# A change to a kernel

A Trainium2 kernel in raw Bass. Each change is traced through the code before it is run; then its result is given, and at the end why.

## The inputs

From the reference program:

~~~python
kernel_name = 'mk_xattn_ffn_d4_seqx_r8_2e6fd9'
~~~

The reference program's inputs, by name, type and shape:

~~~text
x: float32 [16, 128, 128]
ctx_1024: float32 [16, 128, 128]
mask_BxS2_bk0: bool [16, 128]
L0_xattn_wq: float32 [128, 128]
L0_xattn_bq: float32 [128]
L0_xattn_wk: float32 [128, 128]
L0_xattn_bk: float32 [128]
L0_xattn_wv: float32 [128, 128]
L0_xattn_bv: float32 [128]
L0_xattn_wo: float32 [128, 128]
L0_xattn_bo: float32 [128]
L0_ffn_w_r1: float32 [128, 32]
L0_ffn_b_r1: float32 [32]
L0_ffn_w_r2: float32 [32, 8]
L0_ffn_b_r2: float32 [8]
L0_ffn_w_h1: float32 [128, 32]
L0_ffn_b_h1: float32 [32]
L0_ffn_w_h2: float32 [32, 1]
L0_ffn_b_h2: float32 [1]
L0_ffn_expert_w1: float32 [8, 256, 64]
L0_ffn_expert_b1: float32 [8, 64]
L0_ffn_expert_w2: float32 [8, 64, 384]
L0_ffn_expert_b2: float32 [8, 384]
L0_ffn_w_s1: float32 [256, 64]
L0_ffn_b_s1: float32 [64]
L0_ffn_w_s2: float32 [64, 384]
L0_ffn_b_s2: float32 [384]
L0_ffn_shared_weight: float32 []
L0_ffn_w_f1: float32 [128, 256]
L0_ffn_b_f1: float32 [256]
L0_ffn_w_f2: float32 [256, 128]
L0_ffn_b_f2: float32 [128]
L0_ffn_integration_weight: float32 [128]
L0_ffn_mu: float32 [128]
L1_xattn_Wq: float32 [128, 128]
L1_xattn_bq: float32 [128]
L1_xattn_Wk: float32 [128, 128]
L1_xattn_bk: float32 [128]
L1_xattn_Wv: float32 [128, 128]
L1_xattn_bv: float32 [128]
L1_xattn_Wo: float32 [128, 128]
L1_xattn_bo: float32 [128]
L1_xattn_w1: float32 [64, 3]
L1_xattn_b1: float32 [64]
L1_xattn_w2: float32 [64, 64]
L1_xattn_b2: float32 [64]
L1_xattn_w3: float32 [1, 64]
L1_xattn_b3: float32 [1]
L1_ffn_router_w: float32 [128, 14]
L1_ffn_w1: float32 [14, 128, 256]
L1_ffn_b1: float32 [14, 256]
L1_ffn_w2: float32 [14, 256, 128]
L1_ffn_b2: float32 [14, 128]
L2_xattn_Wq1: float32 [128, 128]
L2_xattn_Wk1: float32 [128, 128]
L2_xattn_Wv1: float32 [128, 128]
L2_xattn_Wq2: float32 [128, 128]
L2_xattn_Wk2: float32 [128, 128]
L2_xattn_Wv2: float32 [128, 128]
L2_xattn_fc1_w: float32 [128, 128]
L2_xattn_fc1_b: float32 [128]
L2_xattn_fc2_w: float32 [128, 128]
L2_xattn_fc2_b: float32 [128]
L2_xattn_ln1_g: float32 [128]
L2_xattn_ln1_b: float32 [128]
L2_xattn_ln2_g: float32 [128]
L2_xattn_ln2_b: float32 [128]
L2_xattn_ln3_g: float32 [128]
L2_xattn_ln3_b: float32 [128]
L2_ffn_w_q: float32 [2048, 128]
L2_ffn_keys: float32 [8, 32, 2, 128]
L2_ffn_expert_down: float32 [1024, 128]
L2_ffn_expert_up: float32 [1024, 128]
L2_ffn_norm_w: float32 [128]
L3_xattn_Wq: float32 [128, 128]
L3_xattn_Wk: float32 [128, 128]
L3_xattn_Wv: float32 [128, 128]
L3_xattn_Wo: float32 [128, 128]
L3_xattn_bo: float32 [128]
L3_ffn_weight: float32 [128, 128]
L3_ffn_gate_w: float32 [8, 128]
L3_ffn_lora_U: float32 [8, 16, 128]
L3_ffn_lora_V: float32 [8, 128, 16]
~~~

## The kernel

This version passes the check below. Parts that the changes do not touch are left out, as marked.

~~~python
import concourse.bass as bass
from concourse import mybir
from contextlib import ExitStack, contextmanager
import math
F32 = mybir.dt.float32
BF16 = mybir.dt.bfloat16
U8 = mybir.dt.uint8
U32 = mybir.dt.uint32
ALU = mybir.AluOpType
ACT = mybir.ActivationFunctionType
AX = mybir.AxisListType
B, S, D = 16, 128, 128
NH, HD = 16, 8
P = 128
# ... lines 15 to 20 left out
SCORE_SCALE = float(HD) ** -0.5
MASKED = 100000.0
NEG = -1.0e30
LN_EPS, RMS_EPS = 1e-5, 1e-6
LOG_T_MIN, LOG_T_MAX = math.log(0.1), math.log(10.0)
CH = 512
NCH = B * S // CH
# ... lines 28 to 30 left out
    def new_semaphore(name):
        taken.append(nc.alloc_semaphore(name=name))
        return taken[-1]
# ... lines 34 to 44 left out
        self.banks, self.filled, self.freed = banks, filled, freed
    def bank(self, name):
        return self.banks[self.place[name][0]]
# ... lines 48 to 50 left out
    def wait_free(self, pe, name, i):
        k, value = self._value(name, i)
        pe.wait_ge(self.freed[k], value)
    def fill(self, ins, name):
        ins.then_inc(self.filled[self.place[name][0]], 1)
    def wait_filled(self, eng, name, i):
        k, value = self._value(name, i)
        eng.wait_ge(self.filled[k], value)
    def free(self, ins, name):
        ins.then_inc(self.freed[self.place[name][0]], 1)
    def wait_freed(self, eng, name, i):
        k, value = self._value(name, i)
        eng.wait_ge(self.freed[k], value + 1)
class Chain:
    def __init__(self, eng, sem, per_pass):
        self.eng, self.sem, self.per_pass = eng, sem, per_pass
        self.i, self.n = 0, 0
    def begin(self, i):
        self.i, self.n = i, 0
# ... lines 70 to 73 left out
    def end(self):
        assert self.n == self.per_pass, (self.n, self.per_pass)
def layernorm(nc, m, tag, rms_gain=None, keep=None):
    x, xnT, identity = m["x"], m["xnT"], m["identity"]
    with cleared_semaphores(nc) as new_semaphore, ExitStack() as ctx:
        def sb(name, shape):
            return ctx.enter_context(nc.sbuf_tensor(f"{tag}_{name}", shape, F32))
        def sem(name):
            return new_semaphore(f"{tag}_{name}")
        stats = sb("stats", [P, B, 6])
        mean_var = sb("mean_var", [P, B, 2])
        var_eps, square = sb("var_eps", [P, B]), sb("square", [P, B])
        rstd = sb("rstd", [P, B])
# ... lines 87 to 93 left out
        pool_step = sem("pool_step")
        rstd_made = sem("rstd_made")
# ... lines 96 to 156 left out
    x, xnT, ctxT, identity = m["x"], m["xnT"], m["ctxT"], m["identity"]
    PAIRS, KINDS, AHEAD = 2, 4, 5
    with cleared_semaphores(nc) as new_semaphore, ExitStack() as ctx:
        def sb(name, shape):
            return ctx.enter_context(nc.sbuf_tensor(f"{tag}_{name}", shape, F32))
        def ps(name, shape):
            return ctx.enter_context(nc.psum_tensor(f"{tag}_{name}", shape, F32))
        def sem(name):
            return new_semaphore(f"{tag}_{name}")
        q_all, k_heads = sb("q_all", [P, B, T, S]), sb("k_heads", [P, B, T, J, S])
        neg_max = [sb(f"neg_max{r}", [P, P]) for r in range(2)]
        probs = [sb(f"probs{r}", [P, G, J, T, S]) for r in range(2)]
# ... lines 169 to 227 left out
            def project(n):
                i, kind = n // KINDS, n % KINDS
                if n >= KINDS:
                    pe.wait_ge(stored, n)
                elif n >= 2:
                    pe.wait_ge(stored, n - 1)
                weights, source = (w["wk"], ctxT) if kind < T else (w["wq"], xnT)
                mm(projection_bank(n)[:, :, :], weights[:, kind % T, :], source[:, 4 * i:4 * i + 4, :],
                   start=True, stop=True).then_inc(projected, 1)
# ... lines 237 to 271 left out
            def flip(b):
                pe.wait_ge(max_taken, 2 * b + 2)
                if b >= 2:
                    pe.wait_ge(v_stored, b - 1)
                if b == 0:
                    pe.wait_ge(stored, KINDS)
                nc.tensor.transpose(side_ps[:, 0, :], neg_max[b % 2][:, :], identity[:, :]).then_inc(max_flipped, 1)
# ... lines 279 to 403 left out
            def add(c):
                dve.wait_ge(bo_added, c // 4 + 1)
                dve.wait_ge(out_made, c + 1)
                V.tensor_tensor(x[:, c, :], x[:, c, :], o_ps[c % 2][:, 1, :], ALU.add).then_inc(added, 1)
# ... lines 408 to 424 left out
        def sb(name, shape):
            m[name] = ctx.enter_context(nc.sbuf_tensor(f"{tag}_{name}", shape, F32))
# ... lines 427 to 437 left out
    x, xnT, ctxT, identity = m["x"], m["xnT"], m["ctxT"], m["identity"]
# ... lines 439 to 441 left out
        def sb(name, shape):
            return ctx.enter_context(nc.sbuf_tensor(f"{tag}_{name}", shape, F32))
        def ps(name, shape):
            return ctx.enter_context(nc.psum_tensor(f"{tag}_{name}", shape, F32))
        def sem(name):
            return new_semaphore(f"{tag}_{name}")
        neg_max = [sb(f"neg_max{r}", [P, P]) for r in range(2)]
        exps = [sb(f"exps{r}", [P, G, J, T, S]) for r in range(2)]
        squares = [sb(f"squares{r}", [P, G, J, T, S]) for r in range(2)]
        sums = sb("sums", [P, S])
# ... lines 452 to 526 left out
            def flip(b):
                pe.wait_ge(max_taken, 2 * b + 2)
                if b:
                    pe.wait_ge(q_shifted, b)
                else:
                    pe.wait_ge(stored, KINDS)
                nc.tensor.transpose(side_ps[:, 0, :], neg_max[b % 2][:, :], identity[:, :]).then_inc(max_flipped, 1)
# ... lines 534 to 630 left out
        def sb(name, shape):
            return ctx.enter_context(nc.sbuf_tensor(f"{tag}_{name}", shape, F32))
        def ps(name, shape):
            return ctx.enter_context(nc.psum_tensor(f"{tag}_{name}", shape, F32))
# ... lines 635 to 640 left out
        own = sb("own", [P, B, T, HT])
# ... lines 642 to 649 left out
            def product(out, weights, terms, **group):
                return nc.tensor.matmul(out, weights, terms, **(group or dict(start=True, stop=True)))
# ... lines 652 to 710 left out
def attend_tempered(nc, m, w, tag, meanwhile):
    x, ctxT, identity, q_all, k_heads = m["x"], m["ctxT"], m["identity"], m["q_all"], m["k_heads"]
    with cleared_semaphores(nc) as new_semaphore, ExitStack() as ctx:
        def sb(name, shape):
            return ctx.enter_context(nc.sbuf_tensor(f"{tag}_{name}", shape, F32))
        def ps(name, shape):
            return ctx.enter_context(nc.psum_tensor(f"{tag}_{name}", shape, F32))
        def sem(name):
            return new_semaphore(f"{tag}_{name}")
        probs = [sb(f"probs{r}", [P, G, J, T, S]) for r in range(2)]
# ... lines 721 to 724 left out
        scores = [ps(f"scores{k}", [P, 2, J, T, S]) for k in range(2)]
# ... lines 726 to 860 left out
            def add(c):
                dve.wait_ge(bo_added, c // 4 + 1)
                dve.wait_ge(out_made, c + 1)
                V.tensor_tensor(x[:, c, :], x[:, c, :], out_ps[:, 0, :], ALU.add).then_inc(added, 1)
# ... lines 865 to 878 left out
def refine_experts(nc, m, w, tag, meanwhile):
    E, PAIRS, ITERS, DT = 8, 4, 2, 0.1
    ALPHA, BETA, GATE = range(3)
# ... lines 882 to 911 left out
    x, xnT, identity = m["x"], m["xnT"], m["identity"]
# ... lines 913 to 915 left out
    def steps():
        for n, (it, c) in enumerate(CONTROLS):
            for g, (r, part) in enumerate(PARTS[it]):
                yield n, it, c, g, r, part
    with cleared_semaphores(nc) as new_semaphore, ExitStack() as ctx:
        def sb(name, shape, dt=F32):
            return ctx.enter_context(nc.sbuf_tensor(f"{tag}_{name}", shape, dt))
        def sem(name):
            return new_semaphore(f"{tag}_{name}")
        def ps(name):
            return ctx.enter_context(nc.psum_tensor(f"{tag}_{name}", [P, CH], F32))
        def pair(name, shape, dt=F32):
# ... lines 928 to 951 left out
        work = Banks(names, [ps(f"work{k}") for k in range(2)],
                     [sem(f"work_filled{k}") for k in range(2)], [sem(f"work_freed{k}") for k in range(2)])
# ... lines 954 to 959 left out
        logs_made, act_step, dve_step = sem("logs_made"), sem("act_step"), sem("dve_step")
# ... lines 961 to 996 left out
            def mm(out, lhs, rhs, start=True, stop=True):
                return nc.tensor.matmul(out, lhs, rhs, start=start, stop=stop)
# ... lines 999 to 1173 left out
        def _(dve):
            V = nc.vector
            pre, own = Chain(dve, sw_ready, 0), Chain(dve, dve_step, 0)
            TT, TS, STT = V.tensor_tensor, V.tensor_scalar, V.scalar_tensor_tensor
# ... lines 1178 to 1344 left out
def top1_experts(nc, m, w, tag, meanwhile):
# ... lines 1346 to 1348 left out
    LAG, RING = 2, 5
    W1, W2, B1, B2 = 0, F2 * P, 2 * F2 * P, 2 * F2 * P + F2
    x, xnT, identity = m["x"], m["xnT"], m["identity"]
    with cleared_semaphores(nc) as new_semaphore, ExitStack() as ctx:
        def sb(name, shape, dt=F32):
            return ctx.enter_context(nc.sbuf_tensor(f"{tag}_{name}", shape, dt))
        def sem(name):
            return new_semaphore(f"{tag}_{name}")
        def ps(name, shape):
            return ctx.enter_context(nc.psum_tensor(f"{tag}_{name}", shape, F32))
        rows = sb("rows", [P, B, D])
        layernorm(nc, m, tag + "_ln", keep=rows)
        best, below, exps = sb("best", [P, B]), sb("below", [P, B, E]), sb("exps", [P, B, E])
        rank, first = sb("rank", [P, B, E]), sb("first", [P, B])
        hot, running = sb("hot", [P, E, B]), sb("running", [P, E, B])
        in_row, steps, tiles, ends = sb("in_row", [P, E]), sb("over", [P, E, B]), sb("tiles", [P, E]), sb("ends", [P, E])
# ... lines 1365 to 1368 left out
        sorted_sb, y_sb = sb("sorted", [P, NT, D]), sb("y", [P, NT, D])
        xs = [sb(f"xs{k}", [P, GT, P]) for k in range(2)]
# ... lines 1371 to 1381 left out
        turned, xs_stored, hidden_made, gelu_made = [sem(n) for n in ("turned", "xs_stored", "hidden_made", "gelu_made")]
# ... lines 1383 to 1385 left out
        dve_step = sem("dve_step")
# ... lines 1387 to 1463 left out
        def _(act):
            A = nc.scalar
            act.wait_ge(below_made, 1)
            A.activation(exps[:, :, :], below[:, :, :], ACT.Exp).then_inc(exps_made, 1)
            for j in range(NT):
# ... lines 1469 to 1471 left out
                for f in range(F2):
                    A.activation(hidden[j % 4][:, f, :], hidden_ps[j % 2][:, f, :], ACT.Gelu,
                                 bias=held[j % RING][:, B1 + f:B1 + f + 1]).then_inc(gelu_made, 1)
        @block.vector
        def _(dve):
# ... lines 1477 to 1492 left out
            V.tensor_reduce(in_row[:, :], hot[:, :, :], AX.X, ALU.add).then_inc(in_row_made, 1)
# ... lines 1494 to 1507 left out
            own(V.tensor_tensor(past[:, :, :], m["iota128"][:, 0:NT].unsqueeze(2).broadcast_to([P, NT, E]),
                                ends[:, :].unsqueeze(1).broadcast_to([P, NT, E]), ALU.is_ge))
# ... lines 1510 to 1515 left out
            def store_turned(g):
                dve.wait_ge(turned, g + 1)
# ... lines 1518 to 1520 left out
                V.tensor_copy(xs[g % 2][:, 0:n, :], turn_ps[g % 2][:, 0:n, :]).then_inc(xs_stored, 1)
            store_turned(0)
            for j in range(NT + LAG):
                if j < NT and j % GT == 1 and j // GT + 1 < NG:
                    store_turned(j // GT + 1)
                if j >= LAG:
                    dve.wait_ge(y_made, j - LAG + 1)
                    V.tensor_tensor(y_sb[:, j - LAG, :], y_ps[(j - LAG) % 2][:, :],
                                    held[(j - LAG) % RING][:, B2:B2 + D], ALU.add).then_inc(y_stored, 1)
# ... lines 1530 to 1533 left out
def gated_lora(nc, m, w, tag, meanwhile):
    E, R = 8, 16
    x, xnT, identity = m["x"], m["xnT"], m["identity"]
    layernorm(nc, m, tag + "_ln")
    with cleared_semaphores(nc) as new_semaphore, ExitStack() as ctx:
        def sb(name, shape):
            return ctx.enter_context(nc.sbuf_tensor(f"{tag}_{name}", shape, F32))
        def ps(name, shape):
            return ctx.enter_context(nc.psum_tensor(f"{tag}_{name}_ps", shape, F32))
        neg_top, total, inv = sb("neg_top", [P, B]), sb("total", [P, B]), sb("inv", [P, B])
# ... lines 1544 to 1547 left out
        flip_ps, out_ps = ps("flip", [P, 4, S]), [ps(f"out{k}", [P, 4, S]) for k in range(2)]
        gated, projected, below_made, exps_made, step = \
            [new_semaphore(f"{tag}_{n}") for n in ("gated", "projected", "below_made", "exps_made", "step")]
        low_made, flipped, flip_stored, out_made, added = \
            [new_semaphore(f"{tag}_{n}") for n in ("low_made", "flipped", "flip_stored", "out_made", "added")]
# ... lines 1553 to 1557 left out
        def _(pe):
# ... lines 1559 to 1566 left out
            for i in range(NCH):
# ... lines 1568 to 1570 left out
                for q in range(4):
                    ins = nc.tensor.transpose(flip_ps[:, q, :], low[i][:, q].rearrange("p e r -> p (e r)"),
                                              identity[:, :])
# ... lines 1574 to 1577 left out
                for q in range(4):
                    o = out_ps[i % 2][:, q, :]
                    mm(o, xnT[:, 4 * i + q, :], w["weight"][:, :], start=True, stop=False)
# ... lines 1581 to 1583 left out
        def _(act):
            act.wait_ge(below_made, 1)
            nc.scalar.activation(exps[:, :, :], below[:, :, :], ACT.Exp).then_inc(exps_made, 1)
            for i in range(NCH):
                act.wait_ge(flipped, i + 1)
                nc.scalar.copy(low_t[i][:, :, :], flip_ps[:, :, :]).then_inc(flip_stored, 1)
        @block.vector
        def _(dve):
            V = nc.vector
            chain = Chain(dve, step, 0)
            def add(i):
                dve.wait_ge(out_made, i + 1)
                xs = x[:, 4 * i:4 * i + 4, :]
                V.tensor_tensor(xs, xs, out_ps[i % 2][:, :, :], ALU.add).then_inc(added, 1)
            def each_gate(row):
                return row[:, :].unsqueeze(2).broadcast_to([P, B, E])
            dve.wait_ge(gated, 1)
            chain(V.tensor_reduce(neg_top[:, :], gate_ps[:, :, 0:E], AX.X, ALU.max, negate=True))
            V.tensor_tensor(below[:, :, :], gate_ps[:, :, 0:E], each_gate(neg_top), ALU.add).then_inc(below_made, 1)
            dve.wait_ge(exps_made, 1)
            chain(V.tensor_reduce(total[:, :], exps[:, :, :], AX.X, ALU.add))
            chain(V.reciprocal(inv[:, :], total[:, :]))
            chain(V.scalar_tensor_tensor(gate[:, :, :], exps[:, :, :], 1.0 / R, each_gate(inv), ALU.mult, ALU.mult))
            for i in range(NCH):
                dve.wait_ge(projected, i + 1)
                V.tensor_tensor(low[i].rearrange("p q e r -> p (q e) r"),
                                low_ps[i].rearrange("p q (e r) -> p (q e) r", r=R),
                                gate[:, 4 * i:4 * i + 4, :].rearrange("p q e -> p (q e)").unsqueeze(2)
                                .broadcast_to([P, 4 * E, R]), ALU.mult).then_inc(low_made, 1)
            for i in range(NCH):
                add(i)
class Stream:
# ... lines 1616 to 1832 stand in the diff
    FAR = 1.0e30
    x, xnT, identity = m["x"], m["xnT"], m["identity"]
    layernorm(nc, m, tag + "_ln", rms_gain=w["norm_w"])
    with cleared_semaphores(nc) as new_semaphore, ExitStack() as ctx:
        def sb(name, shape):
            return ctx.enter_context(nc.sbuf_tensor(f"{tag}_{name}_sb", shape, F32))
        def sem(name):
            return new_semaphore(f"{tag}_{name}")
        def ps(name, shape):
            return ctx.enter_context(nc.psum_tensor(f"{tag}_{name}", shape, F32))
# ... lines 1843 to 1852 left out
        hid = [sb(f"hid{r}", [P, K, GB, K]) for r in range(2)]
        second_sim = [sb(f"second_sim{r}", [P, H, K]) for r in range(2)]
        fold, others, top = carve([H, 2, K]), carve([H, K]), carve([H, 2, 8])
        pairs, best, least = carve([H, 28]), carve([H, 8]), carve([H, 1])
        out_t = carve([GB, S])
        sim_ps = [ps(f"sim_ps{r}", [P, H, 2, K]) for r in range(2)]
        work_ps = [ps(f"work_ps{r}", [P, 4, S]) for r in range(WORK)]
        given_ps = ps("given_ps", [P, 8, 4, K])
# ... lines 1861 to 1866 left out
        work_filled, work_freed = [sem(f"work_filled{k}") for k in range(WORK)], [sem(f"work_freed{k}") for k in range(WORK)]
        dve_step, pool_step = sem("dve_step"), sem("pool_step")
        def chunks(i):
            if i < 2 or (i - 2) // GB + 1 >= NCH:
                return []
            return [((i - 2) // GB + 1, 2 * ((i - 2) % GB) + c) for c in range(2)]
        def out_group(i):
            return (i - GB - 1) // GB if i > GB and (i - GB - 1) % GB == 0 and (i - GB - 1) // GB < NCH else None
        ROUNDS = range(B + 4)
        uses = [("fold", 0, 0)] + [("hid", 0, c) for c in range(KK)]
# ... lines 1877 to 1889 left out
        def bank(use):
            return work_ps[place[use] % WORK]
        def wait_free(eng, use):
            n = place[use]
            if n >= WORK:
                eng.wait_ge(work_freed[n % WORK], n // WORK)
        def fill(ins, use):
            ins.then_inc(work_filled[place[use] % WORK], 1)
        def wait_filled(eng, use):
            eng.wait_ge(work_filled[place[use] % WORK], place[use] // WORK + 1)
        def free(ins, use):
            ins.then_inc(work_freed[place[use] % WORK], 1)
        def wait_freed(eng, use):
            eng.wait_ge(work_freed[place[use] % WORK], place[use] // WORK + 1)
# ... lines 1904 to 1909 left out
        def _(pe):
            mm = nc.tensor.matmul
            def score(b):
# ... lines 1913 to 1916 left out
                mm(sim_ps[b % 2][:, :, :, :], xnT[:, b, :], fold[:, :, :, :], start=True, stop=True).then_inc(sim_made, 1)
            def hide(g, c):
                use = ("hid", g, c)
                wait_free(pe, use)
                tokens = xnT[:, GB * g:GB * g + GB, :].rearrange("p q (u j s) -> p j (q u) s", u=4, j=4)
# ... lines 1922 to 1936 left out
            def project_out(g):
# ... lines 1938 to 1940 left out
                for k in range(K):
                    for j in range(4):
                        rows = slice(K * j, K * j + K)
# ... lines 1944 to 1947 left out
            def finish(g):
                use = ("finish", g, 0)
                for j in range(4):
                    wait_freed(pe, ("out", g, j))
                wait_free(pe, use)
# ... lines 1953 to 1955 left out
            use = ("fold", 0, 0)
# ... lines 1957 to 1977 left out
        def _(act):
            A = nc.scalar
            def gelu(g, c):
                use = ("hid", g, c)
                wait_filled(act, use)
                act_out = hid[g % 2][:, 4 * c:4 * c + 4, :, :].rearrange("p k q t -> p k (q t)")
                free(A.activation(act_out, bank(use)[:, :, :], ACT.Gelu), use)
            def store_half(b):
# ... lines 1986 to 1988 left out
                A.copy(second_sim[b % 2][:, :, :], sim_ps[b % 2][:, :, 1, :]).then_inc(half_stored, 1)
            def spread(b):
# ... lines 1991 to 1995 left out
                for u in range(4):
                    rows = slice(K * u, K * u + K)
                    A.copy(blocks[rows, :, u, :], right_t[rows, :, :]).then_inc(blocks_made, 1)
            def store_out(g):
                if g:
                    wait_filled(act, ("finish", g - 1, 0))
                for j in range(4):
                    use = ("out", g, j)
# ... lines 2004 to 2027 left out
            def wide(a):
                return a.unsqueeze(2).broadcast_to([P, H, 2, K])
            def each(a):
                return a.unsqueeze(3).broadcast_to([P, H, 2, K])
# ... lines 2032 to 2052 left out
        def _(dve):
# ... lines 2054 to 2074 left out
            def weigh(b):
                g, q = b // GB, b % GB
                if q == 0:
                    for c in range(KK - WORK, KK):
                        wait_freed(dve, ("hid", g, c))
                dve.wait_ge(given_made, b + 1)
                hidden = hid[g % 2][:, :, q, :].rearrange("p k (u s) -> p k u s", u=4)
                V.tensor_tensor(hidden, hidden, given_ps.rearrange("p s u k -> p k u s"), ALU.mult).then_inc(weighted, 1)
# ... lines 2083 to 2096 left out
            def turn(b):
# ... lines 2098 to 2106 left out
            def add(g):
                use = ("finish", g, 0)
                wait_filled(dve, use)
                xs = x[:, GB * g:GB * g + GB, :]
                free(V.tensor_tensor(xs, xs, bank(use)[:, :, :], ALU.add), use)
# ... lines 2112 to 2124 left out
def bf16(constant):
    import numpy as np
    bits = np.ascontiguousarray(constant, np.float32).view(np.uint32) >> 16
    return np.ascontiguousarray(bits.astype(np.uint16)).view(np.float32)
def _layout(a):
# ... lines 2130 to 2135 left out
    neg = np.where(p[None, :] > p[:, None], NEG, 0.0)
# ... lines 2137 to 2194 left out
def pack(arrays):
    import numpy as np
    packed, where, width = {}, {}, {}
# ... lines 2198 to 2204 left out
        where[name] = (g, width.get(g, 0), v.shape)
# ... lines 2206 to 2208 left out
def _layout_ffn(a, out):
# ... lines 2210 to 2213 left out
    E = 8
# ... lines 2215 to 2220 left out
    out["l0f_row_expert"] = (2 * np.arange(4)[None, :] + p[:, None] // 64).astype(f)
# ... lines 2222 to 2237 left out
    out["l0f_split_rows"] = ((p[:, None] % 32) // E == np.arange(3)[None]).astype(f)
# ... lines 2239 to 2252 left out
        a["L1_ffn_w1"].transpose(1, 0, 2), a["L1_ffn_w2"].reshape(14, 2, P, P).transpose(2, 0, 1, 3).reshape(P, 14, 256),
        a["L1_ffn_b1"].reshape(14, 2, P).transpose(2, 0, 1), np.broadcast_to(a["L1_ffn_b2"][None], (P, 14, P))], axis=2)
    out["l1f_before"] = (p[:, None] < p[None, :]).astype(f)
    out["l1f_steps"] = np.broadcast_to(float(P) * np.arange(B, dtype=f), (P, B))
    out["l1f_from_last"] = np.broadcast_to(14 - np.arange(14, dtype=f), (P, 14))
    out["l3f_weight"] = a["L3_ffn_weight"].T
    out["l3f_gate"] = a["L3_ffn_gate_w"].T
# ... lines 2260 to 2268 stand in the diff
    out["l2f_norm_w"] = a["L2_ffn_norm_w"][:, None]
    out["l2f_w_q"] = a["L2_ffn_w_q"].reshape(16, P, P).transpose(1, 0, 2)
    out["l2f_keys"] = a["L2_ffn_keys"].transpose(3, 0, 2, 1).reshape(P, 16, 32)
    out["l2f_down"] = a["L2_ffn_expert_down"].T.reshape(P, 32, 32).transpose(0, 2, 1)
    out["l2u_up"] = np.tile(a["L2_ffn_expert_up"].reshape(32, 32, P), (4, 1, 1))
LAYERS = ("l0_xattn", "l0_ffn", "l1_xattn", "l1_ffn", "l2_xattn", "l2_ffn", "l3_xattn", "l3_ffn")
IN_PLACE_OF = {"l2f": "l0f", "l2u": "l1f", "l3": "l0"}
def build(nc, dram, where, out, layers=LAYERS):
    with ExitStack() as ctx:
        m, group, loaded = {}, {}, {}
        for n, d in dram.items():
# ... lines 2280 to 2285 left out
            group[n] = ctx.enter_context(nc.sbuf_tensor(n + "_in", shape, d.dtype))
        for late, early in IN_PLACE_OF.items():
            group[late] = group[early]
        for n, d in dram.items():
            loaded[n] = ctx.enter_context(nc.semaphore(n + "_loaded"))
# ... lines 2291 to 2293 left out
        for name, (g, first, shape) in where.items():
# ... lines 2295 to 2297 left out
            ap = group[g][0:shape[0], first:first + size]
# ... lines 2299 to 2310 left out
        m["xnT"] = ctx.enter_context(nc.sbuf_tensor("xnT", [P, B, S], F32))
        stored = ctx.enter_context(nc.semaphore("stored"))
        slots_filled = ctx.enter_context(nc.semaphore("slots_filled"))
# ... lines 2314 to 2316 left out
        def fill_slots(sp):
            sp.dma_start(m["sorted_dram"].rearrange("(j p) d -> p j d", p=P),
                         m["identity"][:, :].unsqueeze(1).broadcast_to([P, slots // P, D])).then_inc(slots_filled, 16)
# ... lines 2320 to 2328 left out
        with nc.Block() as block:
            @block.sync
            def _(sp):
                load(sp, "x", "common", "l0", "ctxT", *[n for n in m if n in dram and n not in ALONE])
                wait(sp, "x", "common")
                wait(sp, "l0", "ctxT", *[n for n in m if n in dram and n not in ALONE])
# ... lines 2335 to 2345 left out
        if layers != LAYERS:
            first = [r[2] for r in run if r[0] == layers[0]][0]
            with nc.Block() as block:
                @block.sync
                def _(sp):
                    if first in IN_PLACE_OF:
                        wait(sp, IN_PLACE_OF[first])
                        load(sp, first)
                    wait(sp, first)
# ... lines 2355 to 2362 left out
def kernel(**inputs):
# ... lines 2364 to 2367 left out
    arrays, where = _layout({k: np.asarray(v) for k, v in inputs.items()})
# ... lines 2369 to 2374 left out
~~~

## The check

Each version is built for the chip and then run in the instruction-level simulator with its race detector on. The run must end, and the outputs must be finite and agree with the reference within bounds. A version can fail by a data race, a semaphore race, a deadlock, NaN or inf, wrong values, a read of memory that it has not written, or a refusal by the build. The simulator fills memory that was never written with NaN and refuses most reads of bytes that still belong to an earlier tile.

## Change 1, to the kernel above

~~~diff
--- before.py
+++ after.py
@@ -1616,217 +1616,248 @@
     pass
 def two_attentions(nc, m, w, tag, meanwhile):
     x, xnT, ctxT, identity = m["x"], m["xnT"], m["ctxT"], m["identity"]
-    layernorm(nc, m, tag + "_ln")
+    Q4 = [P, 4, S]
+    SKEW = 1
+    ATTEND = ("project", "values", "scores", "length", "mask", "top", "exp", "flip", "pv", "stats", "scale", "turn")
+    STAGES = [(name, a) for a in range(2) for name in ATTEND]
+    STAGES += [("widen", 2), ("narrow", 2), ("stats", 2), ("scale", 2), ("add", 2)]
+    ORDER = [(name, a, c) for _, c, name, a in
+             sorted((n + SKEW * c, c, name, a) for n, (name, a) in enumerate(STAGES) for c in range(NCH))]
     with cleared_semaphores(nc) as new_semaphore, ExitStack() as ctx:
-        Q4 = [P, 4, S]
-        names = ["res0"]
-        for a in range(2):
-            names += [f"{n}{a}" for n in ("q", "k", "v", "scores", "length", "flip", "pv", "xT")]
-        names += ["hid", "fc"]
-        BANKS = 4
-        def stream(n):
-            st = Stream()
-            def sb(name, shape):
-                return ctx.enter_context(nc.sbuf_tensor(f"{tag}_{name}{n}_sb", shape, F32))
-            def sem(name):
-                return new_semaphore(f"{tag}_{name}{n}")
-            st.first = 4 * n
-            st.xc, st.ctx_c = sb("xc", Q4), sb("ctx_c", Q4)
-            st.res = [sb("res0", Q4), sb("res1", Q4), sb("res2", Q4)]
-            st.qT, st.kT, st.v = sb("qT", Q4), sb("kT", Q4), sb("v", Q4)
-            st.sT = sb("sT", Q4)
-            st.masked, st.probs, st.probsT = sb("masked", Q4), sb("probs", Q4), sb("probsT", Q4)
-            st.nonzero, st.length, st.length_all = sb("nonzero", [1, 4, S]), sb("length", [1, 4]), sb("length_all", [P, 4])
-            st.neg_max, st.sums, st.inv = sb("neg_max", [P, 4]), sb("sums", [P, 4]), sb("inv", [P, 4])
-            st.y, st.z = sb("y", Q4), sb("z", Q4)
-            st.stats, st.mean_var = sb("stats", [P, 4, 6]), sb("mean_var", [P, 4, 2])
-            st.var_eps, st.rstd = sb("var_eps", [P, 4]), sb("rstd", [P, 4])
-            st.hid = sb("hid", Q4)
-            st.banks = Banks(names, [ctx.enter_context(nc.psum_tensor(f"{tag}_bank{n}{k}", Q4, F32))
-                                     for k in range(BANKS)],
-                             [sem(f"bank{k}_filled") for k in range(BANKS)], [sem(f"bank{k}_freed") for k in range(BANKS)])
-            st.inputs_set, st.length_made, st.neg_made = sem("inputs_set"), sem("length_made"), sem("neg_made")
-            st.probs_made, st.eps_added, st.rstd_made = sem("probs_made"), sem("eps_added"), sem("rstd_made")
-            st.stage_made, st.dve_step = sem("stage_made"), sem("dve_step")
-            return st
-        streams = [stream(n) for n in range(2)]
-        PASSES = NCH // len(streams)
+        def sb(name, shape, dt=F32):
+            return ctx.enter_context(nc.sbuf_tensor(f"{tag}_{name}_sb", shape, dt))
+        def sem(name):
+            return new_semaphore(f"{tag}_{name}")
+        def ps(name):
+            return ctx.enter_context(nc.psum_tensor(f"{tag}_{name}", Q4, F32))
+        def chunk(name, shape=Q4, dt=F32):
+            return [sb(f"{name}{c}", shape, dt) for c in range(NCH)]
+        rows = sb("rows", [P, B, D])
+        layernorm(nc, m, tag + "_ln", keep=rows)
+        qT, kT, v, z, sT = chunk("qT"), chunk("kT"), chunk("v"), chunk("z"), chunk("sT")
+        probs, probsT, hid = qT, kT, qT
+        res = [[rows[:, 4 * c:4 * c + 4, :] for c in range(NCH)], chunk("res1"), chunk("res2")]
+        nonzero, length = chunk("nonzero", [P, 4]), chunk("length", [4, 1])
+        neg = chunk("neg", [4, S], BF16)
+        raw_max, neg_max = chunk("raw_max", [P, 4]), chunk("neg_max", [P, 4])
+        sums, inv = chunk("sums", [P, 4]), chunk("inv", [P, 4])
+        stats, mean_var = chunk("stats", [P, 4, 6]), chunk("mean_var", [P, 4, 2])
+        var_eps, rstd = chunk("var_eps", [P, 4]), chunk("rstd", [P, 4])
+        last_b = sb("last_b", [P, D])
+        uses = {"project": ("q", "k"), "values": ("v",), "flip": ("flip",), "pv": ("pv",),
+                "turn": ("turned",), "widen": ("hid",), "narrow": ("fc",)}
+        work = Banks([(use, a, c) for name, a, c in ORDER for use in uses.get(name, ())], [ps(f"work{k}") for k in range(3)],
+                     [sem(f"work_filled{k}") for k in range(3)], [sem(f"work_freed{k}") for k in range(3)])
+        scores = Banks([(a, c) for name, a, c in ORDER if name == "scores"], [ps(f"scores{k}") for k in range(4)],
+                       [sem(f"scores_filled{k}") for k in range(4)], [sem(f"scores_freed{k}") for k in range(4)])
+        counts = Banks([(a, c) for name, a, c in ORDER if name == "scores"], [ps("counts")],
+                       [sem("counts_filled")], [sem("counts_freed")])
+        nonzero_made, length_made, neg_made, neg_max_made = [
+            [sem(f"{n}{c}") for c in range(NCH)] for n in ("nonzero_made", "length_made", "neg_made", "neg_max_made")]
+        eps_added, rstd_made, normed, res_made = [
+            [sem(f"{n}{c}") for c in range(NCH)] for n in ("eps_added", "rstd_made", "normed", "res_made")]
+        shifted, bias_made = sem("shifted"), sem("bias_made")
+        dve_step, pool_step = sem("dve_step"), sem("pool_step")
         block = ctx.enter_context(nc.Block())
+        def wide(row):
+            return row[:, :].unsqueeze(1).broadcast_to(Q4)
+        def tokens(t, c):
+            return t[:, 4 * c:4 * c + 4, :]
         @block.sync
         def _(sp):
             meanwhile(sp)
         @block.gpsimd
         def _(pool):
-            with pool.Fori(0, PASSES) as i:
-                for n in range(3):
-                    for st in streams:
-                        pool.wait_ge(st.eps_added, i * 3 + n + 1)
-                        nc.gpsimd.tensor_tensor(st.rstd[:, :], st.var_eps[:, :], m["minus_half"][:, 0:4], ALU.pow) \
-                            .then_inc(st.rstd_made, 1)
+            own = Chain(pool, pool_step, 0)
+            TT = nc.gpsimd.tensor_tensor
+            def power(n, c):
+                pool.wait_ge(eps_added[c], n + 1)
+                TT(rstd[c][:, :], var_eps[c][:, :], m["minus_half"][:, 0:4], ALU.pow).then_inc(rstd_made[c], 1)
+            def keep_residual(a, c):
+                pool.wait_ge(normed[c], a + 1)
+                out = res[a + 1][c][:, :, :]
+                own(TT(out, z[c][:, :, :], wide(w[f"ln{a + 1}_g"]), ALU.mult))
+                TT(out, out, wide(last_b) if a else wide(w["ln1_b"]), ALU.add).then_inc(res_made[c], 1)
+            own(TT(last_b[:, :], w["ln2_b"][:, :], w["fc2_b"][:, :], ALU.add))
+            for c in range(NCH):
+                xs = tokens(x, c)
+                TT(xs, xs, wide(w["ln3_b"]), ALU.add).then_inc(shifted, 1)
+            for name, a, c in ORDER:
+                if name == "stats":
+                    power(a, c)
+                if name == "turn":
+                    keep_residual(a, c)
         @block.tensor
         def _(pe):
-            def each(st, name, i, products):
-                st.banks.wait_free(pe, name, i)
-                for out, lhs, rhs in products:
-                    ins = nc.tensor.matmul(out, lhs, rhs, start=True, stop=True)
-                st.banks.fill(ins, name)
-            def flip(st, name, i, source):
-                st.banks.wait_free(pe, name, i)
+            mm = nc.tensor.matmul
+            def product(use, a, c, terms):
+                work.wait_free(pe, (use, a, c), 0)
+                bank = work.bank((use, a, c))
+                for where, lhs, rhs in terms:
+                    ins = mm(bank[where], lhs, rhs, start=True, stop=True)
+                work.fill(ins, (use, a, c))
+            def transposed(use, a, c, source):
+                work.wait_free(pe, (use, a, c), 0)
                 for q in range(4):
-                    ins = nc.tensor.transpose(st.banks.bank(name)[:, q, :], source[:, q, :], identity[:, :])
-                st.banks.fill(ins, name)
-            def project(st, i, a):
-                q_in, kv_in = (st.sT, st.ctx_c) if a else (st.xc, st.xc)
-                if a:
-                    st.banks.wait_freed(pe, "xT0", i)
-                each(st, f"q{a}", i, [(st.banks.bank(f"q{a}")[:, :, :], w[f"Wq{a + 1}"][:, :], q_in[:, :, :])])
-                each(st, f"k{a}", i, [(st.banks.bank(f"k{a}")[:, :, :], w[f"Wk{a + 1}"][:, :], kv_in[:, :, :])])
-                each(st, f"v{a}", i, [(st.banks.bank(f"v{a}")[:, q, :], kv_in[:, q, :], w[f"Wv{a + 1}"][:, :])
-                                      for q in range(4)])
-            for st in streams:
-                for s in st.banks.freed:
-                    pe.sem_inc(s, 1)
-            with pe.Fori(0, PASSES) as i:
-                for st in streams:
-                    pe.wait_ge(st.inputs_set, i + 1)
-                    flip(st, "res0", i, st.xc)
-                for a in range(2):
-                    for st in streams:
-                        project(st, i, a)
-                    for st in streams:
-                        st.banks.wait_freed(pe, f"q{a}", i)
-                        st.banks.wait_freed(pe, f"k{a}", i)
-                        each(st, f"scores{a}", i, [(st.banks.bank(f"scores{a}")[:, q, :], st.qT[:, q, :], st.kT[:, q, :])
-                                                   for q in range(4)])
-                    for st in streams:
-                        pe.wait_ge(st.length_made, i * 2 + a + 1)
-                        each(st, f"length{a}", i, [(st.banks.bank(f"length{a}")[:, 0, 0:4], m["ones_sq"][0:1, :],
-                                                    st.length[:, :])])
-                    for st in streams:
-                        pe.wait_ge(st.probs_made, i * 2 + a + 1)
-                        flip(st, f"flip{a}", i, st.probs)
-                    for st in streams:
-                        st.banks.wait_freed(pe, f"flip{a}", i)
-                        st.banks.wait_freed(pe, f"v{a}", i)
-                        each(st, f"pv{a}", i, [(st.banks.bank(f"pv{a}")[:, q, :], st.probsT[:, q, :], st.v[:, q, :])
-                                               for q in range(4)])
-                    for st in streams:
-                        pe.wait_ge(st.stage_made, i * 3 + a + 1)
-                        flip(st, f"xT{a}", i, st.res[a + 1])
-                for st in streams:
-                    st.banks.wait_freed(pe, "xT1", i)
-                    each(st, "hid", i, [(st.banks.bank("hid")[:, :, :], w["fc1_w"][:, :], st.sT[:, :, :])])
-                for st in streams:
-                    st.banks.wait_freed(pe, "hid", i)
-                    each(st, "fc", i, [(st.banks.bank("fc")[:, q, :], st.hid[:, q, :], w["fc2_w"][:, :]) for q in range(4)])
+                    ins = nc.tensor.transpose(work.bank((use, a, c))[:, q, :], source[:, q, :], identity[:, :])
+                work.fill(ins, (use, a, c))
+            ALL = (slice(None), slice(None), slice(None))
+            def quarter(q):
+                return slice(None), q, slice(None)
+            for freed in work.freed + scores.freed + counts.freed:
+                pe.sem_inc(freed, 1)
+            for name, a, c in ORDER:
+                source = tokens(ctxT if a else xnT, c)
+                if name == "project":
+                    if a:
+                        work.wait_freed(pe, ("turned", 0, c), 0)
+                    product("q", a, c, [(ALL, w[f"Wq{a + 1}"][:, :], sT[c][:, :, :] if a else source)])
+                    product("k", a, c, [(ALL, w[f"Wk{a + 1}"][:, :], source)])
+                elif name == "values":
+                    product("v", a, c, [(quarter(q), source[:, q, :], w[f"Wv{a + 1}"][:, :]) for q in range(4)])
+                elif name == "scores":
+                    work.wait_freed(pe, ("q", a, c), 0)
+                    work.wait_freed(pe, ("k", a, c), 0)
+                    scores.wait_free(pe, (a, c), 0)
+                    bank = scores.bank((a, c))
+                    for q in range(4):
+                        mm(bank[:, q, :], qT[c][:, q, :], kT[c][:, q, :], start=(q == 0), stop=False)
+                    if a == 0:
+                        mm(bank[:, :, :], m["ident_bf"][:, :], m["future_bf"][:, :, :], start=False, stop=False)
+                    counts.wait_free(pe, (a, c), 0)
+                    for q in range(4):
+                        ins = mm(counts.bank((a, c))[:, 0, q:q + 1], kT[c][:, q, :], qT[c][:, q, 0:1], start=True, stop=True)
+                    counts.fill(ins, (a, c))
+                elif name == "length":
+                    pe.wait_ge(nonzero_made[c], a + 1)
+                    mm(counts.bank((a, c))[0:4, 1, 0:1], nonzero[c][:, :], m["ones_sq"][:, 0:1],
+                       start=True, stop=True).then_inc(length_made[c], 1)
+                elif name == "mask":
+                    pe.wait_ge(neg_made[c], a + 1)
+                    bank = scores.bank((a, c))
+                    for q in range(4):
+                        ins = mm(bank[:, q, :], m["pick_bf"][0:4, q, :], neg[c][:, :], start=False, stop=(q == 3))
+                    scores.fill(ins, (a, c))
+                elif name == "flip":
+                    scores.wait_freed(pe, (a, c), 0)
+                    transposed("flip", a, c, probs[c])
+                elif name == "pv":
+                    work.wait_freed(pe, ("flip", a, c), 0)
+                    work.wait_freed(pe, ("v", a, c), 0)
+                    product("pv", a, c, [(quarter(q), probsT[c][:, q, :], v[c][:, q, :]) for q in range(4)])
+                elif name == "turn":
+                    pe.wait_ge(normed[c], a + 1)
+                    transposed("turned", a, c, z[c])
+                elif name == "widen":
+                    work.wait_freed(pe, ("turned", 1, c), 0)
+                    product("hid", a, c, [(ALL, w["fc1_w"][:, :], sT[c][:, :, :])])
+                elif name == "narrow":
+                    work.wait_freed(pe, ("hid", a, c), 0)
+                    product("fc", a, c, [(quarter(q), hid[c][:, q, :], w["fc2_w"][:, :]) for q in range(4)])
         @block.scalar
         def _(act):
             A = nc.scalar
-            def store(st, name, i, out):
-                st.banks.wait_filled(act, name, i)
-                st.banks.free(A.copy(out[:, :, :], st.banks.bank(name)[:, :, :]), name)
-            with act.Fori(0, PASSES) as i:
-                for st in streams:
-                    A.copy(st.xc[:, :, :], xnT[:, bass.ds(i * 8 + st.first, 4), :])
-                    A.copy(st.ctx_c[:, :, :], ctxT[:, bass.ds(i * 8 + st.first, 4), :]).then_inc(st.inputs_set, 1)
-                for st in streams:
-                    store(st, "res0", i, st.res[0])
-                for a in range(2):
-                    for st in streams:
-                        store(st, f"q{a}", i, st.qT)
-                        store(st, f"k{a}", i, st.kT)
-                    for st in streams:
-                        act.wait_ge(st.neg_made, i * 2 + a + 1)
-                        for q in range(4):
-                            ins = A.activation(st.probs[:, q, :], st.masked[:, q, :], ACT.Exp, bias=st.neg_max[:, q:q + 1],
-                                               scale=SCORE_SCALE, accum_out=st.sums[:, q:q + 1])
-                        ins.then_inc(st.probs_made, 1)
-                    for st in streams:
-                        store(st, f"flip{a}", i, st.probsT)
-                    for st in streams:
-                        store(st, f"xT{a}", i, st.sT)
-                for st in streams:
-                    st.banks.wait_filled(act, "hid", i)
-                    st.banks.free(A.activation(st.hid[:, :, :], st.banks.bank("hid")[:, :, :], ACT.Relu,
-                                               bias=w["fc1_b"][:, 0:1]), "hid")
+            def store(use, a, c, out):
+                work.wait_filled(act, (use, a, c), 0)
+                work.free(A.copy(out[:, :, :], work.bank((use, a, c))[:, :, :]), (use, a, c))
+            for name, a, c in ORDER:
+                if name == "project":
+                    store("q", a, c, qT[c])
+                    store("k", a, c, kT[c])
+                elif name == "values":
+                    store("v", a, c, v[c])
+                elif name == "exp":
+                    act.wait_ge(neg_max_made[c], a + 1)
+                    for q in range(4):
+                        ins = A.activation(probs[c][:, q, :], scores.bank((a, c))[:, q, :], ACT.Exp,
+                                           bias=neg_max[c][:, q:q + 1], scale=SCORE_SCALE, accum_out=sums[c][:, q:q + 1])
+                    scores.free(ins, (a, c))
+                elif name == "flip":
+                    store("flip", a, c, probsT[c])
+                elif name == "turn":
+                    use = ("turned", a, c)
+                    work.wait_filled(act, use, 0)
+                    work.free(A.activation(sT[c][:, :, :], work.bank(use)[:, :, :], ACT.Identity,
+                                           scale=w[f"ln{a + 1}_gain"][:, 0:1], bias=w[f"ln{a + 1}_shift"][:, 0:1]), use)
+                elif name == "widen":
+                    use = ("hid", a, c)
+                    work.wait_filled(act, use, 0)
+                    work.free(A.activation(hid[c][:, :, :], work.bank(use)[:, :, :], ACT.Relu, bias=w["fc1_b"][:, 0:1]), use)
         @block.vector
         def _(dve):
             V = nc.vector
-            for st in streams:
-                st.chain = Chain(dve, st.dve_step, 23)
-            def wide(row):
-                return row[:, :].unsqueeze(1).broadcast_to(Q4)
-            def norm(st, i, n, out):
-                z, y = st.z, st.y
+            own = Chain(dve, dve_step, 0)
+            def count(a, c):
+                counts.wait_filled(dve, (a, c), 0)
+                V.tensor_scalar(nonzero[c][:, :], counts.bank((a, c))[:, 0, 0:4], 0.0, None, ALU.not_equal) \
+                    .then_inc(nonzero_made[c], 1)
+            def measure_length(a, c):
+                dve.wait_ge(length_made[c], a + 1)
+                counts.free(V.tensor_copy(length[c][:, :], counts.bank((a, c))[0:4, 1, 0:1]), (a, c))
+                counts.wait_freed(dve, (a, c), 0)
+                V.tensor_scalar(neg[c][:, :], m["iota128"][0:4, :], length[c][:, 0:1], NEG, ALU.is_ge, ALU.mult) \
+                    .then_inc(neg_made[c], 1)
+            def top(a, c):
+                scores.wait_filled(dve, (a, c), 0)
+                own(V.tensor_reduce(raw_max[c][:, :], scores.bank((a, c))[:, :, :], AX.X, ALU.max, negate=True))
+                V.tensor_scalar(neg_max[c][:, :], raw_max[c][:, :], SCORE_SCALE, None, ALU.mult) \
+                    .then_inc(neg_max_made[c], 1)
+            def weigh(a, c):
+                use = ("pv", a, c)
+                scores.wait_freed(dve, (a, c), 0)
+                own(V.reciprocal(inv[c][:, :], sums[c][:, :]))
+                work.wait_filled(dve, use, 0)
+                if a:
+                    dve.wait_ge(res_made[c], a)
                 for q in range(4):
-                    ins = V.bn_stats(st.stats[:, q, :], z[:, q, :])
-                st.chain(ins)
-                V.memset(st.var_eps[:, :], LN_EPS)
+                    ins = V.scalar_tensor_tensor(z[c][:, q, :], work.bank(use)[:, q, :], inv[c][:, q:q + 1],
+                                                 res[a][c][:, q, :], ALU.mult, ALU.add)
+                work.free(ins, use)
+                work.wait_freed(dve, use, 0)
+            def narrow(a, c):
+                use = ("fc", a, c)
+                work.wait_filled(dve, use, 0)
+                dve.wait_ge(res_made[c], 2)
+                work.free(V.tensor_tensor(z[c][:, :, :], work.bank(use)[:, :, :], res[2][c][:, :, :], ALU.add), use)
+                work.wait_freed(dve, use, 0)
+            def statistics(a, c):
+                V.memset(var_eps[c][:, :], LN_EPS)
                 for q in range(4):
-                    ins = V.bn_aggr(st.mean_var[:, q, :], st.stats[:, q, :])
-                st.chain(ins)
-                V.tensor_tensor(st.var_eps[:, :], st.var_eps[:, :], st.mean_var[:, :, 1], ALU.add) \
-                    .then_inc(st.eps_added, 1)
-                yield
-                dve.wait_ge(st.rstd_made, i * 3 + n + 1)
+                    ins = V.bn_stats(stats[c][:, q, :], z[c][:, q, :])
+                own(ins)
                 for q in range(4):
-                    ins = V.tensor_scalar(y[:, q, :], z[:, q, :], st.mean_var[:, q, 0:1], st.rstd[:, q:q + 1],
+                    ins = V.bn_aggr(mean_var[c][:, q, :], stats[c][:, q, :])
+                own(ins)
+                V.tensor_tensor(var_eps[c][:, :], var_eps[c][:, :], mean_var[c][:, :, 1], ALU.add).then_inc(eps_added[c], 1)
+            def scale(a, c):
+                dve.wait_ge(rstd_made[c], a + 1)
+                for q in range(4):
+                    ins = V.tensor_scalar(z[c][:, q, :], z[c][:, q, :], mean_var[c][:, q, 0:1], rstd[c][:, q:q + 1],
                                           ALU.subtract, ALU.mult)
-                st.chain(ins)
-                st.chain(V.tensor_tensor(z[:, :, :], y[:, :, :], wide(w[f"ln{n + 1}_g"]), ALU.mult))
-                V.tensor_tensor(out[:, :, :], z[:, :, :], wide(w[f"ln{n + 1}_b"]), ALU.add).then_inc(st.stage_made, 1)
-                dve.wait_ge(st.stage_made, i * 3 + n + 1)
-            def steps(st, i):
-                chain, banks, y, z, neg = st.chain, st.banks, st.y, st.z, st.y
-                chain.begin(i)
-                banks.wait_freed(dve, "res0", i)
-                for a in range(2):
-                    name = f"v{a}"
-                    banks.wait_filled(dve, name, i)
-                    banks.free(V.tensor_copy(st.v[:, :, :], banks.bank(name)[:, :, :]), name)
-                    yield
-                    name = f"scores{a}"
-                    banks.wait_filled(dve, name, i)
-                    chain(V.tensor_scalar(st.nonzero[:, :, :], banks.bank(name)[0:1, :, :], 0.0, None, ALU.not_equal))
-                    V.tensor_reduce(st.length[:, :], st.nonzero[:, :, :], AX.X, ALU.add).then_inc(st.length_made, 1)
-                    yield
-                    banks.wait_filled(dve, f"length{a}", i)
-                    banks.free(V.tensor_copy(st.length_all[:, :], banks.bank(f"length{a}")[:, 0, 0:4]), f"length{a}")
-                    banks.wait_freed(dve, f"length{a}", i)
-                    for q in range(4):
-                        ins = V.tensor_scalar(neg[:, q, :], m["iota128"][:, :], st.length_all[:, q:q + 1], NEG,
-                                              ALU.is_ge, ALU.mult)
-                    chain(ins)
-                    if a == 0:
-                        chain(V.tensor_tensor(neg[:, :, :], neg[:, :, :], wide(m["future_f32"]), ALU.min))
-                    banks.free(V.tensor_tensor(st.masked[:, :, :], neg[:, :, :], banks.bank(name)[:, :, :], ALU.add), name)
-                    banks.wait_freed(dve, name, i)
-                    chain(V.tensor_reduce(st.inv[:, :], st.masked[:, :, :], AX.X, ALU.max, negate=True))
-                    V.tensor_scalar(st.neg_max[:, :], st.inv[:, :], SCORE_SCALE, None, ALU.mult).then_inc(st.neg_made, 1)
-                    yield
-                    dve.wait_ge(st.probs_made, i * 2 + a + 1)
-                    dve.wait_ge(st.neg_made, i * 2 + a + 1)
-                    chain(V.reciprocal(st.inv[:, :], st.sums[:, :]))
-                    banks.wait_filled(dve, f"pv{a}", i)
-                    for q in range(4):
-                        ins = V.scalar_tensor_tensor(z[:, q, :], banks.bank(f"pv{a}")[:, q, :], st.inv[:, q:q + 1],
-                                                     st.res[a][:, q, :], ALU.mult, ALU.add)
-                    banks.free(ins, f"pv{a}")
-                    banks.wait_freed(dve, f"pv{a}", i)
-                    yield from norm(st, i, a, st.res[a + 1])
-                    yield
-                banks.wait_filled(dve, "fc", i)
-                banks.free(V.tensor_tensor(y[:, :, :], banks.bank("fc")[:, :, :], st.res[2][:, :, :], ALU.add), "fc")
-                banks.wait_freed(dve, "fc", i)
-                chain(V.tensor_tensor(z[:, :, :], y[:, :, :], wide(w["fc2_b"]), ALU.add))
-                yield from norm(st, i, 2, y)
-                xs = x[:, bass.ds(i * 8 + st.first, 4), :]
-                chain(V.tensor_tensor(xs, xs, y[:, :, :], ALU.add))
-                chain.end()
-            with dve.Fori(0, PASSES) as i:
-                turns = [steps(st, i) for st in streams]
-                while turns:
-                    turns = [t for t in turns if next(t, "ended") != "ended"]
+                ins.then_inc(normed[c], 1)
+            def add(a, c):
+                xs = tokens(x, c)
+                dve.wait_ge(normed[c], a + 1)
+                own(V.tensor_tensor(z[c][:, :, :], z[c][:, :, :], wide(w["ln3_g"]), ALU.mult))
+                dve.wait_ge(shifted, c + 1)
+                V.tensor_tensor(xs, xs, z[c][:, :, :], ALU.add)
+            for name, a, c in ORDER:
+                if name == "scores":
+                    count(a, c)
+                elif name == "length":
+                    measure_length(a, c)
+                elif name == "top":
+                    top(a, c)
+                elif name == "pv":
+                    weigh(a, c)
+                elif name == "narrow":
+                    narrow(a, c)
+                elif name == "stats":
+                    statistics(a, c)
+                elif name == "scale":
+                    scale(a, c)
+                elif name == "add":
+                    add(a, c)
 def product_keys(nc, m, w, tag, meanwhile):
     H, K, GB, TERMS = 8, 32, 4, 4
     KK, WORK = K // GB, 4
@@ -2260,9 +2291,12 @@
     out["l3f_down"] = a["L3_ffn_lora_U"].reshape(P, P).T
     out["l3f_up"] = a["L3_ffn_lora_V"].transpose(0, 2, 1).reshape(P, P)
     out["iota128"] = np.broadcast_to(np.arange(P, dtype=f), (P, P))
-    out["future_f32"] = np.where(p[None, :] > p[:, None], NEG, 0.0).astype(f)
+    out["pick_bf"] = bf16(np.broadcast_to(np.eye(4)[:, :, None], (4, 4, P)))
     for n in ("Wq1", "Wk1", "Wv1", "Wq2", "Wk2", "Wv2", "fc1_w", "fc2_w"):
         out["l2_" + n] = a["L2_xattn_" + n]
+    for n in (1, 2):
+        out[f"l2_ln{n}_gain"] = a[f"L2_xattn_ln{n}_g"][:, None]
+        out[f"l2_ln{n}_shift"] = a[f"L2_xattn_ln{n}_b"][:, None]
     out["l2_fc1_b"] = a["L2_xattn_fc1_b"][:, None]
     for n in ("fc2_b", "ln1_g", "ln1_b", "ln2_g", "ln2_b", "ln3_g", "ln3_b"):
         out["l2_" + n] = np.broadcast_to(a["L2_xattn_" + n], (P, P))
~~~

### Trace

1. Hunks in order.
   - `two_attentions` head: adds the `ORDER` list (29 stages, `SKEW = 1`), moves `layernorm` inside the context with `keep=rows`, and replaces the two streams by four chunks. Aliases are `probs, probsT, hid = qT, kT, qT`.
   - PSUM: 3 work banks, 4 score banks, 1 counts bank.
   - gpsimd: takes over `last_b`, the `ln3_b` shift of `x`, and the residual scale and bias.
   - tensor: masks are added by matmul into the score bank, and the length is counted by matmul.
   - scalar: stores `v`, exponentiates straight from PSUM, and applies gain and shift on `turned`.
   - vector: the chain is unrolled and `z` is normalised in place.
   - `_layout`: `future_f32` goes; `pick_bf`, `ln{n}_gain` and `ln{n}_shift` come.

2. Space. PSUM tiles are [128, 4, 128] fp32, 2048 bytes, one bank each; 3+4+1 = 8, as 2×4 before. `layernorm` returns before the `ps` calls, so its tiles are gone by then. SBUF before: 2×(15×2 KiB + 2 KiB `nonzero`) = 64 KiB plus about 0.5 KiB. After: `rows` 8, five chunk sets 40, `res1`/`res2` 16, `neg` 1, `last_b` 0.5 and small rows near 1, about 66.5 KiB. The input group grows by 0.5 KiB or so. Growth is small and the full total cannot be formed from the printed lines.

3. Does `ORDER` allow a deadlock? It is sorted by (n + c, c). At time 3: length c0, scores c1, values c2, project c3. Every engine walks the same list, so it suffices that each wait points to an earlier entry or an earlier step of the same one. `scores(0,1)` needs the counts bank, freed in `length(0,0)`, which stands just before it. `scores(1,0)` at time 14 needs `length(0,3)` at time 6. Score banks: the order is (0,0)..(0,3),(1,0).., so bank = c, and (1,c) waits for `exp(0,c)`. Work uses are freed in the entry that fills them: q and k in project, v in values, pv in DVE's `weigh`, fc in `narrow`. `res_made` comes from `turn`, `rstd_made` from `stats`, `shifted` from the prologue. No wait points forward.

4. Semaphore values. Each freed semaphore starts with PE's `sem_inc` of 1; a bank's first use needs 1 and its own free makes 2. PE fills use n+1 of a bank only after use n was freed, so increments by ACT and by DVE on one work bank cannot change places. The body of `_value` is left out; the `wait_freed` line with `value + 1` fits this count. `i` is 0 throughout, so pass length plays no part. 56 work uses over 3 banks need no even division at `i` = 0; the old list had 19 over 4.

5. Accumulation bits in a score bank. q=0 has `start=True`, which clears the bits of the whole bank; q=1..3 with start=False find clear bits and overwrite, as the Trainium skill's PSUM page states for disjoint columns. The future matmul and the four `pick_bf` matmuls then add. For a=1 the future one is skipped, as before. Open groups of different chunks lie in different banks. `counts` is another bank, so its `start=True` leaves the score bits alone.

6. Counts. `lhsT = kT[c][:, q, :]`, moving `qT[c][:, q, 0:1]`: out[key, q] = k·q0, which is old row 0 transposed. `nonzero` [128,4] as lhsT with ones [128,1] gives [4,1], one length per batch. PE writes `[0:4, 1, 0:1]` only after `nonzero_made`, which follows DVE's read; DVE copies after `length_made`, then frees. No bank collision remains. `neg` [4,128] = (iota ≥ length)·NEG; `pick_bf[k,q,:]` = δ(k,q), so the product is row q on all 128 partitions. A key with both masks gets about −2e30, finite, and exp gives 0.

7. Does alias `probs = qT` lose q? Exp writes after `neg_max_made`, which follows `scores.wait_filled`, raised by the mask matmul, later on PE than the score and count matmuls. PE matmuls complete in program order by the TensorE page of the Trainium skill. `kT` is rewritten by flip's store, which is later still. For a=1 the store of q follows the fill of q(1,c), after flip(0,c) read `probs`; k(1,c) follows pv(0,c). `hid` follows flip(1,c). All are ordered.

8. `z[c]` is touched by DVE, PE and Pool. First trip: `weigh(0,c)` writes, `work.wait_freed(dve, use)` covers the read by bn_stats, scale writes in place, `normed` = 1 releases PE and Pool. Second: `dve.wait_ge(res_made[c], a)` with a=1 waits for Pool's read, and pv(1,c) filled comes after turned(0,c) on PE. Last: `narrow` waits for `res_made` ≥ 2 and fc filled, after turned(1,c). Then `add` waits for `normed` ≥ 3. Closed.

9. Small rows. `var_eps` memset for a+1 follows `rstd_made` a+1 in scale. The `mean_var` rewrite follows `res_made`, hence `normed`. `sums` for a=1 is written after `neg_max_made` 2, later than the own-waited reciprocal. `neg_max` is rewritten after `scores.wait_freed` in `weigh`. `neg` and `nonzero` are rewritten after `counts.wait_filled` of a=1, behind PE's earlier reads. `inv`, `raw_max` and `length` each carry an own or freed wait before their read.

10. Arithmetic. `sT` = gain·zᵀ + shift per feature partition, equal to the old flip of `res`. `res2` takes `ln2_b + fc2_b`, used only in `narrow`, replacing the later `fc2_b` add; `sT` for fc1 uses `ln2_shift` without `fc2_b`, which is right. x + ln3_b, then + z·ln3_g, equals the old sum. `res[0]` = `rows`; the old `res0` was `xnT` turned back. The write under `keep` is left out; `top1_experts` calls it the same way with the same shape.

11. Operand rules. Pool touches only SBUF. Each DVE instruction has at most one PSUM input. The bf16 write goes to SBUF. bf16 matmuls pair bf16 with bf16. `ident_bf`, `future_bf` and the loader's view of `_bf` names are in left-out lines, so nothing is concluded from them.

12. `add` ends with a write of `x` without an increment. No later instruction in the block reads `x[c]`; the next reader is past the end of the block, whose code is not shown. Pool's shift of `x` comes after `layernorm`'s own block, and `shifted` ≥ c+1 guards the add.

13. Weighing. No ordering, count or value fault was found. The riskiest new access is the reuse of `qT` as `probs` while PE reads it, closed by `scores.wait_filled` ahead of `neg_max_made`. Remaining doubt lies in unseen constants and SBUF room. The forecast is a pass.

Verdict before the run: it passes the check (chance of passing: 83 in 100).

### Result

The version passed the check.

## Why change 1 passed

A near version deadlocked:

~~~text
DeadlockException: Deadlock detected!
simulate(): machine quiescent with 53 timeline(s) still parked — deadlock:
  core 0 I-8549: parked on SemWait { wait: SyncWait { sync_type: semaphore, id: 147, ant_name: Some("l2_eps_added0"), wait_mode: sem_ge_imm, wait_value: Some(2), wait_reg: None }, receive_overhead_ns: 35 }
  core 0 I-8815: parked on SemWait { wait: SyncWait { sync_type: semaphore, id: 119, ant_name: Some("l2_work_freed0"), wait_mode: sem_ge_imm, wait_value: Some(10), wait_reg: None }, receive_overhead_ns: 29 }
[cut]
~~~

From that version to this one:

~~~diff
--- before.py
+++ after.py
@@ -1645,10 +1645,12 @@
         var_eps, rstd = chunk("var_eps", [P, 4]), chunk("rstd", [P, 4])
         last_b = sb("last_b", [P, D])
-        uses = {"project": ("q", "k"), "values": ("v",), "scores": ("count",), "flip": ("flip",), "pv": ("pv",),
+        uses = {"project": ("q", "k"), "values": ("v",), "flip": ("flip",), "pv": ("pv",),
                 "turn": ("turned",), "widen": ("hid",), "narrow": ("fc",)}
-        work = Banks([(use, a, c) for name, a, c in ORDER for use in uses.get(name, ())], [ps(f"work{k}") for k in range(4)],
-                     [sem(f"work_filled{k}") for k in range(4)], [sem(f"work_freed{k}") for k in range(4)])
+        work = Banks([(use, a, c) for name, a, c in ORDER for use in uses.get(name, ())], [ps(f"work{k}") for k in range(3)],
+                     [sem(f"work_filled{k}") for k in range(3)], [sem(f"work_freed{k}") for k in range(3)])
         scores = Banks([(a, c) for name, a, c in ORDER if name == "scores"], [ps(f"scores{k}") for k in range(4)],
                        [sem(f"scores_filled{k}") for k in range(4)], [sem(f"scores_freed{k}") for k in range(4)])
+        counts = Banks([(a, c) for name, a, c in ORDER if name == "scores"], [ps("counts")],
+                       [sem("counts_filled")], [sem("counts_freed")])
         nonzero_made, length_made, neg_made, neg_max_made = [
             [sem(f"{n}{c}") for c in range(NCH)] for n in ("nonzero_made", "length_made", "neg_made", "neg_max_made")]
@@ -1703,6 +1705,6 @@
             def quarter(q):
                 return slice(None), q, slice(None)
-            for bank in work.freed + scores.freed:
-                pe.sem_inc(bank, 1)
+            for freed in work.freed + scores.freed + counts.freed:
+                pe.sem_inc(freed, 1)
             for name, a, c in ORDER:
                 source = tokens(ctxT if a else xnT, c)
@@ -1717,6 +1719,4 @@
                     work.wait_freed(pe, ("q", a, c), 0)
                     work.wait_freed(pe, ("k", a, c), 0)
-                    product("count", a, c, [((slice(None), 0, slice(q, q + 1)), kT[c][:, q, :], qT[c][:, q, 0:1])
-                                            for q in range(4)])
                     scores.wait_free(pe, (a, c), 0)
                     bank = scores.bank((a, c))
@@ -1725,7 +1725,11 @@
                     if a == 0:
                         mm(bank[:, :, :], m["ident_bf"][:, :], m["future_bf"][:, :, :], start=False, stop=False)
+                    counts.wait_free(pe, (a, c), 0)
+                    for q in range(4):
+                        ins = mm(counts.bank((a, c))[:, 0, q:q + 1], kT[c][:, q, :], qT[c][:, q, 0:1], start=True, stop=True)
+                    counts.fill(ins, (a, c))
                 elif name == "length":
                     pe.wait_ge(nonzero_made[c], a + 1)
-                    mm(work.bank(("count", a, c))[0:4, 1, 0:1], nonzero[c][:, :], m["ones_sq"][:, 0:1],
+                    mm(counts.bank((a, c))[0:4, 1, 0:1], nonzero[c][:, :], m["ones_sq"][:, 0:1],
                        start=True, stop=True).then_inc(length_made[c], 1)
                 elif name == "mask":
@@ -1785,13 +1789,11 @@
             own = Chain(dve, dve_step, 0)
             def count(a, c):
-                use = ("count", a, c)
-                work.wait_filled(dve, use, 0)
-                V.tensor_scalar(nonzero[c][:, :], work.bank(use)[:, 0, 0:4], 0.0, None, ALU.not_equal) \
+                counts.wait_filled(dve, (a, c), 0)
+                V.tensor_scalar(nonzero[c][:, :], counts.bank((a, c))[:, 0, 0:4], 0.0, None, ALU.not_equal) \
                     .then_inc(nonzero_made[c], 1)
             def measure_length(a, c):
-                use = ("count", a, c)
                 dve.wait_ge(length_made[c], a + 1)
-                work.free(V.tensor_copy(length[c][:, :], work.bank(use)[0:4, 1, 0:1]), use)
-                work.wait_freed(dve, use, 0)
+                counts.free(V.tensor_copy(length[c][:, :], counts.bank((a, c))[0:4, 1, 0:1]), (a, c))
+                counts.wait_freed(dve, (a, c), 0)
                 V.tensor_scalar(neg[c][:, :], m["iota128"][0:4, :], length[c][:, 0:1], NEG, ALU.is_ge, ALU.mult) \
                     .then_inc(neg_made[c], 1)
~~~

PE, in order, must never wait for a work bank whose release needs a later PE instruction. In the near version `count` was a work use over 4 banks. It was filled in the `scores` entry and freed only in `measure_length`, after PE's length matmul in the `length` entry.

By recount, count(1,0) is work use 32, in bank 0. Before length(1,0) PE still issues v(1,1), q(1,2), k(1,2) and turned(0,3). The last is use 36, bank 0 again, waiting for 1 + 36//4 = 10. That matches `l2_work_freed0` with wait value 10. Count(1,0) had not been freed, and its length matmul stood behind that wait. `l2_eps_added0` at 2 fits Pool's `power(1, 0)`, which is only a victim. The message names no engines, so this pairing is likely, though the numbers fit exactly. In attention 0 at most three uses intervene, so it ran.

Here `counts = Banks(...)` has its own bank, and every work use is freed within the entry that fills it. The counts bank is asked for again in the next `scores` entry. Each chunk's length stands ahead of the next chunk's scores, because the sort puts lower c first at equal time. Three work banks therefore suffice. The rule comes from the code.

On a chip. No chip run of this version is shown, and a pass in the simulator leaves that open.

The trace in hindsight. The forecast was right. Step 3 decided it: "the counts bank, freed in `length(0,0)`, which stands just before it", and "Work uses are freed in the entry that fills them". The near version had the same order, but `count` had no bank of its own there and was the one work use that was not freed in the entry that fills it. Recounted: 29 stages, 56 work uses, 8 banks, and length(0,3) at time 6 against scores(1,0) at time 14.

Step 13 ranked the `qT` alias as the riskiest access, while the near run points to the count bank held across entries. The pass settles, for the simulator, the SBUF room and the constants left open in steps 2 and 11, the `keep` write of step 10 and the left-out `_value` of step 4.

To carry over. When a rotating set of PSUM banks serves an in-order PE queue, count the fills PE issues between a bank's fill and the PE instruction its release depends on. If they reach the number of banks, give that long-held use its own bank.
